# A change to a kernel

A Trainium2 kernel in raw Bass. Each change is traced through the code before it is run; then its result is given, and at the end why.

## The inputs

From the reference program:

~~~python
kernel_name = 'mk_macaron_d1_jaxref_r4_59a067'
~~~

The reference program's inputs, by name, type and shape:

~~~text
L0_attn_x: float32 [4, 2048, 256]
L0_attn_Wq: float32 [256, 256]
L0_attn_Wk: float32 [256, 256]
L0_attn_Wv: float32 [256, 256]
L0_attn_Wproj: float32 [256, 256]
L0_attn_lq1: float32 [16]
L0_attn_lk1: float32 [16]
L0_attn_lq2: float32 [16]
L0_attn_lk2: float32 [16]
L0_ffn_w_gate: float32 [704, 256]
L0_ffn_w_up: float32 [704, 256]
L0_ffn_w_down: float32 [256, 704]
~~~

## The kernel

This version passes the check below. Parts that the changes do not touch are left out, as marked.

~~~python
import math
from contextlib import ExitStack
import concourse.bass as bass
from concourse import mybir
F32 = mybir.dt.float32
F16 = mybir.dt.float16
U32 = mybir.dt.uint32
I32 = mybir.dt.int32
ALU = mybir.AluOpType
ACT = mybir.ActivationFunctionType
AX_X = mybir.AxisListType.X
P = 128
NH = 8
HD = 16
VD = 2 * HD
LAMBDA_INIT = 0.8 - 0.6 * math.exp(-0.3 * 4)
RMS_EPS = float(2.0 ** -23)
LN_EPS = 1e-5
QB = 16
H_SCALE = 2.0 ** -10
SPLIT = ((0, 0), (0, 1), (1, 0))
QK_SCALE = 16.0
GRID_BASE = 2.0 ** 22 * 4 / 3
GRID_SQ = 2.0 ** 22 / 6
TIE_DOWN = -(1.0 - 2.0 ** -22)
SCALE_STEP = 2.0 ** -22
SCALE_UP = -(1.0 + SCALE_STEP)
NTB = 16
NTC = 4
NCH = NTB // NTC
CHUNK = NTC * P
NG = NH // 2
STATS = 3
BATCHES = 4
SLOTS = NCH + 1
DUE = dict(lead=22, spans=(1014, 2922, 53, 684), tail=3915623988536360, early=0.08, mlp1=(54, 14), qkv=(-40, 42), qk=(-86, 215), out=(-629, 241), mlp2=(171, 33),
# ... lines 37 to 45 left out
ST = 2
LANDING = 4.0
XU = 2
HU = 3
# ... lines 50 to 53 left out
GU = 2
BANKS = 3
PARTS = ((0, 240), (240, 480), (480, 704))
WIDTH = PARTS[-1][1]
HALF = P // 2
KTILES = [(lo + i * (hi - lo) // 2, (hi - lo) // 2) for lo, hi in PARTS for i in range(2)]
COST = dict(add_down=0.46, add_out=0.47, copy_o=0.68, copy_xT=0.39, dequant_h=1.46, dequant_x=1.14,
# ... lines 61 to 66 left out
OVERLAP = dict(tensor=0.0, vector=0.08, scalar=0.1, gpsimd=0.04, sync=0.0)
REACH = dict(tensor=0.14, vector=0.04, scalar=0.04, gpsimd=0.08, sync=0.1)
RELEASE = 0.06
DRAIN = 0.14
TILING = dict(scores=1, values=2)
SWITCH = 0.11
def attention_steps():
    out, diagonals = [], 0
    for c in range(BATCHES * NCH):
        mine = c % NCH
        first = (c - mine) * NTC
        for g in range(NG):
            last = NTC * (mine + 1) - 1
            for k in range(last + 1):
                on = k >= NTC * mine
                out.append((c, g, first + k, k == last, (k - NTC * mine) * P if on else 0, diagonals if on else None))
                diagonals += on
    return out
def last_of_batch(c):
    return c // NCH * NCH + NCH - 1
class Plan:
    def __init__(self, nudge):
        self.nudge = nudge
        self.stages = {}
        self.sizes = {}
        self.ring = {}
        self.bank = {}
    def add(self, name, engine, weight, due, needs=(), takes=(), frees=(), lands=0.0):
        weight = COST.get(name[0], weight)
        if engine == "tensor":
            lands += DRAIN
        self.stages[name] = (engine, weight, due + self.nudge.get(name[0], 0),
                             [n for n in needs if n], list(takes), list(frees), lands)
# ... lines 100 to 103 left out
        banks = [[0.0, 0] for _ in range(BANKS)]
# ... lines 105 to 170 left out
ENGINES = ("tensor", "vector", "scalar", "gpsimd", "sync")
def whole_plan():
    plan = Plan(DUE["nudge"])
    add = plan.add
# ... lines 175 to 178 left out
    def fill(name, weight, due, needs, takes=(), frees=()):
        add(name, "tensor", weight, due, needs, [("bank", name), *takes], frees)
    def halved(pas, p, due, made):
        u = ("x", pas, p)
        add(("high_x", *u), "scalar", .65, due, [made], [("x16", (pas, p))])
        add(("low_x", *u), "gpsimd", 1.35, due + .7, [("high_x", *u)], [], [("xu", (pas, p))])
        add(("turn_x", *u), "sync", .2, due + 2, [("low_x", *u)], [("xT16", (pas, p))], [("x16", (pas, p))], lands=3.3)
    def quantise(kind, key, due, needs, takes, frees, times):
        quant, divide, square, grid, points, dequant, high, low, lands = times
# ... lines 188 to 222 left out
    def roots(e, due, needs):
        add(e, "vector", 2.2, due, needs, [("stats", e[1:])])
        add(("rstd", *e[1:]), "gpsimd", 2.9, due + .1, [e])
    due = DUE
    chunks = range(BATCHES * NCH)
    at = [0.0, due["lead"]]
    for c in chunks:
        at.append(at[-1] + due["spans"][c % NCH])
    for _ in range(4):
        at.append(at[-1] + due["tail"])
    def span(x):
        if x < 0:
            return x * due["lead"]
        n = int(x)
        return at[n] + (x - n) * (at[n + 1] - at[n])
# ... lines 238 to 244 left out
        mlp(0, tiles, s0 + due["mlp1"][0] * k, due["mlp1"][1] * k, (0, c))
# ... lines 246 to 324 left out
        mlp(3, tiles, s0 + due["mlp2"][0] * k, due["mlp2"][1] * k, (3, c))
        add(("store", c), "sync", .1, s0 + due["mlp2"][0] * k + 20, [("add_down", 3, t) for t in tiles], lands=LANDING)
    return plan
def steps_of(steps, c):
    return [s for s, st in enumerate(steps) if st[0] == c]
def ordinals(events, kinds):
    return {e: n for n, e in enumerate([e for e in events if e[0] in kinds])}
def macaron_kernel(nc, x, wq, wk, wv, wproj, lq1, lk1, lq2, lk2, w_gate, w_up, w_down, rope, out):
    B, T, C = x.shape
    I = w_gate.shape[0]
    KC = C // P
    KI = -(-I // P)
    KD = I // P
    assert I - KD * P == HALF
    ROW_TILE, ROW_TILES = KTILES[0][1], sum(n == KTILES[0][1] for _, n in KTILES)
    assert I == PARTS[-1][1] and KI == len(KTILES) and max(n for _, n in KTILES) <= P
    assert B == BATCHES and T == NTB * P and C == 256 and NH * VD == C and I % QB == 0
    x_v = x.rearrange("b (n p) f -> b p n f", p=P)
    out_v = out.rearrange("b (n p) f -> b p n f", p=P)
    steps = attention_steps()
    with ExitStack() as ctx:
        def sb(name, shape, dt=F32):
            return ctx.enter_context(nc.sbuf_tensor(name, shape, dt))
        def sem(name):
            return ctx.enter_context(nc.semaphore(name))
        ident = sb("ident", [P, P])
        w_gu_T = sb("w_gu_T", [P, 2, KC, 2 * I], F16)
        w_down_T = sb("w_down_T", [P, 3 * KD + 2, C], F16)
# ... lines 353 to 356 left out
        w_qkv_T = sb("w_qkv_T", [P, 2, KC, 3 * C], F16)
# ... lines 358 to 361 left out
        xb = sb("xb", [P, NTB, C])
# ... lines 363 to 375 left out
        minus_half = sb("minus_half", [P, NTC])
# ... lines 377 to 395 left out
        psum_s = [ctx.enter_context(nc.psum_tensor(f"psum_s{u}", [P, 2, CHUNK], F32)) for u in range(2)]
        psum_o = ctx.enter_context(nc.psum_tensor("psum_o", [P, CHUNK], F32))
        shared = [ctx.enter_context(nc.psum_tensor(f"shared{i}", [P, 512], F32)) for i in range(BANKS)]
# ... lines 399 to 413 left out
        x_loaded = [sem(f"x_loaded{c}") for c in range(NCH)]
        with ExitStack() as setup:
            spare = hq[:, :, :].rearrange("p n f -> p (n f)")
            taken = [0]
            def ssb(*shape):
                at, n = taken[0], math.prod(shape)
                taken[0] += n
                assert taken[0] <= HU * I
                piece = spare[:, at:at + n]
                return piece if len(shape) == 1 else \
                    piece.rearrange("p (a b) -> p a b", a=shape[0])
            def ssem(name):
                return setup.enter_context(nc.semaphore(name))
            NR = KI * C
# ... lines 428 to 434 left out
            w_peak = ssb(2, 5)
# ... lines 436 to 447 left out
            ident_made = ssem("ident_made")
            fills_done = ssem("fills_done")
            w_quantised = ssem("w_quantised")
            w_psum_full = ssem("w_psum_full")
            w_scaled = ssem("w_scaled")
            w_squared = ssem("w_squared")
            w_rounded = ssem("w_rounded")
            w_peak_ready = ssem("w_peak_ready")
            w_peak_all = ssem("w_peak_all")
            w_pow_ready = ssem("w_pow_ready")
            w_high_done = ssem("w_high_done")
            w_low_done = ssem("w_low_done")
            w_att_peak = ssem("w_att_peak")
# ... lines 461 to 474 left out
            def down_piece(first):
                return [down_v[:, r, first:first + P] for r in range(KC)]
# ... lines 477 to 481 left out
            for a in (0, 1, 3):
# ... lines 483 to 485 left out
            value_moves = len(moves)
            for k in range(KC):
                moves.append((3, [w_att[:, 2, r, k * P:(k + 1) * P] for r in range(KC)], P, wv_full[:, k, :], None))
            banks = [psum_s[0][:, 0], psum_s[0][:, 1], psum_s[1][:, 0], psum_s[1][:, 1],
                     psum_o, *shared]
            with nc.Block() as block:
                @block.sync
                def _(sp):
                    for m, w in enumerate((w_gate, w_up)):
                        rows = w_raw[:, m, :].rearrange("p (r f) -> p r f", r=KI)
                        sp.wait_ge(pads_zero, m + 1)
                        full, n = ROW_TILES * ROW_TILE, KTILES[-1][1]
                        sp.dma_start(rows[0:ROW_TILE, 0:ROW_TILES, :],
                                     w[0:full, :].rearrange("(r p) f -> p r f", p=ROW_TILE))\
                            .then_inc(loaded_mlp[m], 16)
                        sp.dma_start(rows[0:n, ROW_TILES:KI, :], w[full:I, :].rearrange("(r p) f -> p r f", p=n))\
                            .then_inc(loaded_mlp[m], 16)
                    w_down_v = w_down.rearrange("(r p) f -> p r f", p=P)
                    sp.dma_start(down_v[:, :, 0:I], w_down_v).then_inc(loaded_mlp[2], 16)
                    sp.dma_start(down_v[:, :, I:I + HALF], w_down_v[:, :, 0:HALF]).then_inc(loaded_mlp[2], 16)
                    for a, w in enumerate((wq, wk, wv, wproj)):
                        sp.dma_start(w_att[:, a], w.rearrange("(r p) f -> p r f", p=P)).then_inc(loaded_att, 16)
                    sp.dma_start(rope_sb[:, :, :], rope.rearrange("(n p) d -> p n d", p=P)).then_inc(loaded_rope, 16)
                    for n, v in enumerate((lq1, lk1, lq2, lk2)):
                        sp.dma_start(lam_in[:, n, :], v.rearrange("(a d) -> a d", a=1).broadcast_to([P, HD]))\
                            .then_inc(loaded_lam, 16)
                    sp.dma_start(xb[:, 0:NTC, :], x_v[0][:, 0:NTC, :]).then_inc(x_loaded[0], 16)
                    sp.wait_ge(loaded_rope, 16)
                @block.gpsimd
                def _(pool):
                    for m in range(2):
                        nc.gpsimd.memset(w_raw[96:P, m, :], 0.0).then_inc(pads_zero, 1)
                        pool.wait_ge(pads_zero, m + 1)
                    nc.gpsimd.memset(ident[:, :], 1.0).then_inc(ident_made, 1)
                    pool.wait_ge(ident_made, 1)
                    nc.gpsimd.affine_select(out=ident[:, :], in_=ident[:, :], compare_op=ALU.is_equal, fill=0.0,
                                            base=0, pattern=[[-1, P]], channel_multiplier=1).then_inc(ident_made, 1)
                    nc.gpsimd.memset(v_sb[:, :, :, :], 1.0).then_inc(fills_done, 1)
                    nc.gpsimd.memset(minus_half[:, :], -0.5).then_inc(fills_done, 1)
                    def peak(m):
                        pool.wait_ge(w_peak_ready, m + 1)
                        nc.gpsimd.partition_all_reduce(w_peak[:, 1, m:m + 1], w_peak[:, 0, m:m + 1], P,
                                                       bass.bass_isa.ReduceOp.max).then_inc(w_peak_all, 1)
                    def quantised_weights(m):
                        pool.wait_ge(w_rounded, m + 1)
                        nb = NR // QB
                        w = w_raw[:, m, :].rearrange("p (b j) -> p b j", j=QB)
                        nc.gpsimd.tensor_tensor(w, w, w_s[:, m, 0:nb].unsqueeze(2).broadcast_to([P, nb, QB]),
                                                ALU.mult).then_inc(w_quantised, 1)
                    for m in range(3):
                        peak(m)
                    for m in range(2):
                        quantised_weights(m)
                    for m in (3, 4):
                        peak(m)
                    quantised_weights(2)
                @block.vector
                def _(dve):
                    count = [0]
                    def done(ins):
                        count[0] += 1
                        ins.then_inc(prep_dve, 1)
                        return count[0]
                    def wait(n):
                        dve.wait_ge(prep_dve, n)
                    def grouped(ap, nb):
                        return ap.rearrange("p (b j) -> p b j", j=QB) if nb else ap
                    def low_parts(matrix):
                        for n, (m, srcs, height, high, low) in enumerate(moves):
                            if m == matrix and low is not None:
                                cols = low.shape[0]
                                dve.wait_ge(w_high_done, n + 1)
                                nc.vector.scalar_tensor_tensor(
                                    low, banks[n % 8][0:cols, 0:len(srcs) * height],
                                    w_pow[0:cols, 1, m:m + 1], high[0:cols],
                                    ALU.mult, ALU.subtract).then_inc(w_low_done, 1)
                    def scaled_weights(m):
                        n, nb = NR, NR // QB
                        dve.wait_ge(loaded_mlp[m], 32)
                        if m < 2:
                            dve.wait_ge(pads_zero, m + 1)
                        w = grouped(w_raw[:, m, 0:n], nb)
                        s, r = w_s[:, m, 0:nb], w_r[:, 0:nb]
                        wait(done(nc.vector.tensor_reduce(s, w, AX_X, ALU.max, apply_absolute_value=True)))
                        wait(done(nc.vector.tensor_scalar(s, s, 1.0 / 6.0, 1e-12, ALU.mult, ALU.max)))
                        nc.vector.tensor_reduce(w_peak[:, 0, m:m + 1], s, AX_X, ALU.max).then_inc(w_peak_ready, 1)
                        wait(done(nc.vector.reciprocal(r, s)))
                        nc.vector.scalar_tensor_tensor(w, w, TIE_DOWN, r.unsqueeze(2).broadcast_to([P, nb, QB]),
                                                       ALU.mult, ALU.mult).then_inc(w_scaled, 1)
                        dve.wait_ge(w_scaled, m + 1)
                    def grid_points(m):
                        n = NR
                        dve.wait_ge(w_squared, m + 1)
                        sq, w = work[:, m * NR:m * NR + n], w_raw[:, m, 0:n]
                        wait(done(nc.vector.scalar_tensor_tensor(w_mag[:, 0:n], sq, GRID_BASE, w, ALU.add, ALU.add)))
                        nc.vector.scalar_tensor_tensor(w, sq, GRID_BASE, w_mag[:, 0:n], ALU.add, ALU.subtract)\
                            .then_inc(w_rounded, 1)
                        dve.wait_ge(w_rounded, m + 1)
                    def powers(m):
                        dve.wait_ge(w_peak_all, m + 1)
                        pw, inv = (w_pow[:, i, m:m + 1] for i in range(2))
                        wait(done(nc.vector.tensor_scalar(pw.bitcast(U32), w_peak[:, 1, m:m + 1].bitcast(U32), 23,
                                                          None, ALU.logical_shift_right)))
                        wait(done(nc.vector.tensor_scalar(inv.bitcast(I32), pw.bitcast(I32), -float(2 ** 23),
                                                          float(254 * 2 ** 23), ALU.mult, ALU.add)))
                        nc.vector.tensor_scalar(pw.bitcast(I32), pw.bitcast(I32), float(2 ** 23), None, ALU.mult)\
                            .then_inc(w_pow_ready, 1)
                        dve.wait_ge(w_pow_ready, m + 1)
                    def attention_peaks():
                        dve.wait_ge(loaded_att, 64)
                        for m, rows in ((3, w_att[:, 0:3]), (4, w_att[:, 3:4])):
                            at = w_peak[:, 0, m:m + 1]
                            wait(done(nc.vector.tensor_reduce(at, rows.rearrange("p a r f -> p (a r f)"), AX_X, ALU.max,
                                                              apply_absolute_value=True)))
                            nc.vector.tensor_scalar(at, at, 1e-30, None, ALU.max).then_inc(w_peak_ready, 1)
                    scaled_weights(0)
                    scaled_weights(1)
                    grid_points(0)
                    powers(0)
                    scaled_weights(2)
                    grid_points(1)
                    powers(1)
# ... lines 608 to 610 left out
                    powers(2)
                    low_parts(1)
                    wait(done(nc.vector.tensor_scalar(tanh_scale[:, :], w_pow[:, 0, 0:1],
                                                        -0.5 * (1.0 - SCALE_STEP), None, ALU.mult)))
                    wait(done(nc.vector.tensor_tensor(h_floor[:, :], w_pow[:, 1, 0:1], w_pow[:, 1, 1:2], ALU.mult)))
                    wait(done(nc.vector.tensor_scalar(h_floor[:, :], h_floor[:, :], 2e-12 * H_SCALE, None, ALU.mult)))
                    wait(done(nc.vector.tensor_scalar(neg_h_floor[:, :], h_floor[:, :], -1.0, None, ALU.mult)))
                    wait(done(nc.vector.tensor_tensor(down_scale[:, :], w_pow[:, 0, 0:1], w_pow[:, 0, 1:2], ALU.mult)))
                    wait(done(nc.vector.scalar_tensor_tensor(down_scale[:, :], down_scale[:, :],
                                                             -0.25 / H_SCALE * (1.0 - 3 * SCALE_STEP),
                                                             w_pow[:, 0, 2:3], ALU.mult, ALU.mult)))
                    powers(3)
                    powers(4)
                    low_parts(2)
                    low_parts(3)
# ... lines 626 to 631 left out
                    for n in range(2):
                        wait(done(nc.vector.tensor_tensor(lam_p[:, n], lam_in[:, 2 * n], lam_in[:, 2 * n + 1], ALU.mult)))
                    nc.vector.tensor_reduce(lam_s[:, :], lam_p[:, :, :], AX_X, ALU.add).then_inc(lam_summed, 1)
                    dve.wait_ge(lam_exp, 1)
                    wait(done(nc.vector.tensor_tensor(neg_lam[:, :], lam_e[:, 1:2], lam_e[:, 0:1], ALU.subtract)))
                    wait(done(nc.vector.tensor_scalar(neg_lam[:, :], neg_lam[:, :], -LAMBDA_INIT, None, ALU.add)))
                    dve.wait_ge(w_high_done, len(moves))
                    wv_T = wv_full[:, :, :].rearrange("p k (h d) -> p k h d", d=VD)
                    wait(done(nc.vector.tensor_reduce(v_mean[:, :, :], wv_T, AX_X, ALU.add)))
                    wait(done(nc.vector.tensor_scalar(v_mean[:, :, :], v_mean[:, :, :], 1.0 / VD, None, ALU.mult)))
                    for k in range(KC):
                        wait(done(nc.vector.tensor_tensor(
                            wv_T[:, k], wv_T[:, k], v_mean[:, k].unsqueeze(2).broadcast_to([P, NH, VD]), ALU.subtract)))
                        high, low = (w_qkv_T[:, i, k, 2 * C:3 * C] for i in range(2))
                        wait(done(nc.vector.tensor_copy(high, wv_full[:, k, :])))
                        wait(done(nc.vector.tensor_tensor(low, wv_full[:, k, :], high, ALU.subtract)))
                @block.tensor
                def _(pe):
                    pe.wait_ge(ident_made, 2)
                    seen = -1
                    for n, (m, srcs, height, high, low) in enumerate(moves):
                        if m != seen:
                            if m < 3:
                                pe.wait_ge(w_quantised, m + 1)
                            elif seen < 3:
                                pe.wait_ge(loaded_att, 64)
                            seen = m
                        if n >= 8:
                            split = [low is not None for _, _, _, _, low in moves[:n - 7]]
                            if split[-1]:
                                pe.wait_ge(w_low_done, sum(split))
                            else:
                                pe.wait_ge(w_high_done, n - 7)
                        cols = srcs[0].shape[1]
                        for i, src in enumerate(srcs):
                            last = nc.tensor.transpose(banks[n % 8][0:cols, i * height:(i + 1) * height], src,
                                                       ident[0:height, 0:height])
                        last.then_inc(w_psum_full, 1)
                @block.scalar
                def _(act):
                    for m in range(3):
                        act.wait_ge(w_scaled, m + 1)
                        nc.scalar.activation(work[:, m * NR:(m + 1) * NR], w_raw[:, m, :], ACT.Square,
                                             scale=math.sqrt(GRID_SQ)).then_inc(w_squared, 1)
                    for n, (m, srcs, height, high, low) in enumerate(moves):
                        act.wait_ge(w_psum_full, n + 1)
                        cols = srcs[0].shape[1]
                        piece = banks[n % 8][0:cols, 0:len(srcs) * height]
                        act.wait_ge(w_pow_ready, m + 1)
                        nc.scalar.activation(high, piece, ACT.Copy, scale=w_pow[0:cols, 1, m:m + 1])\
                            .then_inc(w_high_done, 1)
                    act.wait_ge(lam_summed, 1)
                    nc.scalar.activation(lam_e[:, :], lam_s[:, :], ACT.Exp).then_inc(lam_exp, 1)
# ... lines 685 to 713 left out
        def run(plan):
            order = plan.order()
            BANK = plan.bank
            STAT = plan.ring["stats"]
            OWN = {"x": plan.ring["xu"], "h": plan.ring["hu"]}
            GU_OF = plan.ring["gu"]
            HALVES = {"x": plan.ring["x16"], "h": plan.ring["h16"]}
            TURNED = {"x": plan.ring["xT16"], "h": plan.ring["hT16"]}
            user = {r: {n: u for u, n in plan.ring[r].items()} for r in plan.ring}
            QUANT = ordinals(order["vector"], ("quant_x", "quant_h"))
            DIVIDE = ordinals(order["gpsimd"], ("divide_x", "divide_h"))
            SQUARE = ordinals(order["scalar"], ("square_x", "square_h"))
            GRID = ordinals(order["vector"], ("grid_x", "grid_h", "points_x", "points_h"))
            DEQUANT = ordinals(order["gpsimd"], ("dequant_x", "dequant_h"))
            HIGH = ordinals(order["scalar"], ("high_x", "high_h"))
            LOW = ordinals(order["gpsimd"], ("low_x", "low_h"))
            VAR = ordinals(order["vector"], ("stats",))
            RSTD = ordinals(order["gpsimd"], ("rstd",))
            TANH = ordinals(order["scalar"], ("tanh",))
            NORMED = ordinals(order["vector"], ("norm_x", "norm_heads"))
            COPIED_O = ordinals(order["vector"], ("copy_o",))
            def buffers(kind, key):
                n = OWN[kind][key]
                if kind == "x":
                    i = n % XU
                    return xq[:, i].rearrange("p a f -> p (a f)"), i, 2 * C // QB
                i = n % HU
                return hq[:, i, :], XU + i, I // QB
            def points(kind, key):
                return grid[:, GU_OF[kind, *key] % GU, 0:2 * C if kind == "x" else I]
            def halves(kind, key):
                return x16[:, HALVES[kind][key] % X16] if kind == "x" else h16[:, HALVES[kind][key] % H16]
            def landed(kind, key):
                ring, n = (x_turned, X16) if kind == "x" else (h_turned, H16)
                at = HALVES[kind][key]
                return ring[at % n], 16 * (at // n + 1)
            def last_low(ring, key, size):
                n = plan.ring[ring][key]
                if n < size:
                    return None
                kind = "x" if ring == "xu" else "h"
                return LOW["low_" + kind, kind, *user[ring][n - size]] + 1
            def bank(e):
                return shared[BANK[e][0]]
            def full(e):
                return bank_full[BANK[e][0]], BANK[e][1] + 1
            def read(e):
                return bank_free[BANK[e][0]], BANK[e][1] + 1
            def wait_read(engine, stages):
                last = {}
                for e in stages:
                    last[BANK[e][0]] = max(last.get(BANK[e][0], 0), BANK[e][1] + 1)
                for i, n in last.items():
                    engine.wait_ge(bank_free[i], n)
            def turned_read(kind, key):
                pas, n = key
                if kind == "h":
                    return full(("down", pas, n))
                t = 2 * n + 1
                return full({1: ("project_v", t), 2: ("project_out", t)}.get(pas, ("hidden", pas, t, len(PARTS) - 1)))
            def by_block(ap):
                return ap.rearrange("p (b j) -> p b j", j=QB)
            with nc.Block() as block:
                @block.sync
                def _(sp):
                    def rows(x, c):
                        at = c % NCH * NTC
                        return x[c // NCH][:, at:at + NTC, :], xb[:, at:at + NTC, :]
                    def load(c):
                        src, dst = rows(x_v, c)
                        sp.dma_start(dst, src).then_inc(x_loaded[c % NCH], 16)
                    for c in range(1, NCH):
                        load(c)
                    stored = 0
                    for e in order["sync"]:
                        if e[0] == "store":
                            c = e[1]
                            wait_read(sp, [("down", 3, t) for t in range(NTC * c, NTC * (c + 1))])
                            dst, src = rows(out_v, c)
                            sp.dma_start(dst, src).then_inc(out_stored, 16)
                            stored += 1
                        elif e[0] == "load":
                            sp.wait_ge(out_stored, 16 * stored)
                            load(e[1])
                        elif e[0] in ("turn_x", "turn_h"):
                            kind, key = e[1], e[2:]
                            sp.wait_ge(low_ready, LOW["low_" + kind, *e[1:]] + 1)
                            n, size = TURNED[kind][key], XT16 if kind == "x" else HT16
                            if n >= size:
                                before = user["xT16" if kind == "x" else "hT16"][n - size]
                                sp.wait_ge(*turned_read(kind, before))
                            to = xT16[:, n % XT16].rearrange("p s i k t -> p (s i k) t") if kind == "x" \
                                else hT16[:, n % HT16]
                            sp.dma_start_transpose(to, halves(kind, key).rearrange("p s f -> p (s f)"))\
                                .then_inc(landed(kind, key)[0], 16)
                        elif e[0] == "turn_qk":
                            t = e[1]
                            c, i = t // NTC, t % NTC
                            if i == 0 and c >= 2:
                                sp.wait_ge(scores_full, 2 * (steps_of(steps, c - 2)[-1] + 1))
                            if i == 0 and c >= SLOTS:
                                sp.wait_ge(scores_full, 2 * (steps_of(steps, last_of_batch(c - SLOTS))[-1] + 1))
                            sp.wait_ge(lo_ready, 2 * t + 2)
                            for st, to in ((st_k, k_stack[:, c % SLOTS, :, i * P:(i + 1) * P]),
                                           (st_q, q_stack[:, c % 2, :, i * P:(i + 1) * P])):
                                sp.dma_start_transpose(to, st[:, t % ST].rearrange("p a s d -> p (a s d)"))\
                                    .then_inc(turned[t % ST], 16)
                    sp.wait_ge(out_stored, 16 * stored)
# ... lines 822 to 956 left out
                    def done(ins):
                        count[0] += 1
                        ins.then_inc(dve_done, 1)
                        return count[0]
                    def wait(n):
                        if n > waited[0]:
                            dve.wait_ge(dve_done, n)
                            waited[0] = n
                    def mine(e):
                        if BANK[e][1]:
                            dve.wait_ge(bank_free[BANK[e][0]], BANK[e][1])
                        return bank(e)
                    def block_scales(e, src, i, nb, floor):
                        am, q, r = mine(e)[:, 0:nb], qscale[:, i, 0:nb], rscale[:, i, 0:nb]
                        nc.vector.tensor_reduce(am, by_block(src), AX_X, ALU.max, apply_absolute_value=True)\
                            .then_inc(full(e)[0], 1)
                        dve.wait_ge(*full(e))
                        nc.vector.tensor_scalar(q, am, SCALE_UP / 6.0, floor, ALU.mult, ALU.min).then_inc(read(e)[0], 1)
                        dve.wait_ge(*read(e))
                        nc.vector.reciprocal(r, q).then_inc(scales_ready, 1)
# ... lines 977 to 1175 left out
                def _(pe):
                    for e in order["tensor"]:
                        if e in BANK and BANK[e][1]:
                            pe.wait_ge(bank_free[BANK[e][0]], BANK[e][1])
                        if e[0] == "hidden":
# ... lines 1181 to 1186 left out
                            for n, (k, x, w) in enumerate(parts):
                                last = nc.tensor.matmul(bank(e)[:, 0:2 * (hi - lo)], xs[:, x, t % 2, k, :],
                                                        w_gu_T[:, w, k, 2 * lo:2 * hi],
                                                        start=n == 0, stop=n == len(parts) - 1)
                            last.then_inc(full(e)[0], 1)
                        elif e[0] == "down":
                            pas, t = e[1:]
                            pe.wait_ge(*landed("h", (pas, t)))
                            hs = hT16[:, TURNED["h"][pas, t] % HT16]
                            parts = [(k, P, w * KD + k) for k in range(KD) for w in range(2)]
                            parts += [(KD, P, 2 * KD), (KD, HALF, 2 * KD + 1)]
                            parts += [(KD + 1 + k, P, 2 * KD + 2 + k) for k in range(KD)]
                            for i, (k, n, w) in enumerate(parts):
                                last = nc.tensor.matmul(bank(e)[:, 0:C], hs[0:n, k, :], w_down_T[0:n, w, :],
                                                        start=i == 0, stop=i == len(parts) - 1)
                            last.then_inc(full(e)[0], 1)
                        elif e[0] in ("project_qk", "project_v"):
                            t = e[1]
# ... lines 1205 to 1262 left out
def rope_table(T):
    import numpy as np
    inv_freq = 1.0 / 10000.0 ** (np.arange(0, HD, 2, dtype=np.float32) / HD)
    freqs = np.outer(np.arange(T, dtype=np.float32), inv_freq)
    cos, sin = np.cos(freqs), np.sin(freqs)
    return np.concatenate([cos, cos, sin, -sin], axis=1).astype(np.float32)
_INS = ["L0_attn_x", "L0_attn_Wq", "L0_attn_Wk", "L0_attn_Wv", "L0_attn_Wproj", "L0_attn_lq1", "L0_attn_lk1",
        "L0_attn_lq2", "L0_attn_lk2", "L0_ffn_w_gate", "L0_ffn_w_up", "L0_ffn_w_down"]
def kernel(**inputs):
# ... lines 1272 to 1278 left out
    args = [nc.dram_tensor(name, a.shape, mybir.dt.from_np(a.dtype), kind="ExternalInput").ap()
            for name, a in arrays.items()]
    out = nc.dram_tensor("out", shape, F32, kind="ExternalOutput").ap()
# ... lines 1282 to 1285 left out
~~~

## The check

Each version is built for the chip and then run in the instruction-level simulator with its race detector on. The run must end, and the outputs must be finite and agree with the reference within bounds. A version can fail by a data race, a semaphore race, a deadlock, NaN or inf, wrong values, a read of memory that it has not written, or a refusal by the build. The simulator fills memory that was never written with NaN and refuses most reads of bytes that still belong to an earlier tile.

## Change 1, to the kernel above

~~~diff
--- before.py
+++ after.py
@@ -33,7 +33,7 @@
 STATS = 3
 BATCHES = 4
 SLOTS = NCH + 1
-DUE = dict(lead=22, spans=(1014, 2922, 53, 684), tail=3915623988536360, early=0.08, mlp1=(54, 14), qkv=(-40, 42), qk=(-86, 215), out=(-629, 241), mlp2=(171, 33),
+DUE = dict(lead=22, spans=(1014, 2922, 53, 684, 1014, 2922, 53, 684, 1014, 2922, 53, 684), tail=3915623988536360, early=0.08, mlp1=(54, 14), qkv=(-40, 42), qk=(-86, 215), out=(-629, 241), mlp2=(171, 33),
            nudge=dict(add_down=40, add_out=37, copy_o=-9, copy_xT=-55, dequant_h=69, dequant_x=6,
                       divide_h=-12, divide_x=-7, down=-24, exp=52, gate=-16, grid_x=58,
                       head_stats=-35, heads_out=46, hidden=-77, high_h=-8, high_x=12, load=-14,
@@ -82,6 +82,8 @@
                 out.append((c, g, first + k, k == last, (k - NTC * mine) * P if on else 0, diagonals if on else None))
                 diagonals += on
     return out
+def span_of(c):
+    return c % NCH + (0 if c < NCH else 2 * NCH if c >= (BATCHES - 1) * NCH else NCH)
 def last_of_batch(c):
     return c // NCH * NCH + NCH - 1
 class Plan:
@@ -227,7 +229,7 @@
     chunks = range(BATCHES * NCH)
     at = [0.0, due["lead"]]
     for c in chunks:
-        at.append(at[-1] + due["spans"][c % NCH])
+        at.append(at[-1] + due["spans"][span_of(c)])
     for _ in range(4):
         at.append(at[-1] + due["tail"])
     def span(x):
@@ -432,7 +434,8 @@
             w_mag = work[:, 3 * NR:4 * NR]
             w_s = ssb(3, NR // QB)
             w_r = ssb(NR // QB)
-            w_peak = ssb(2, 5)
+            w_peak = ssb(5)
+            w_top = ssb(2)
             w_pow = ssb(2, 5)
             wv_full = ssb(KC, C)
             v_mean = ssb(KC, NH)
@@ -453,11 +456,16 @@
             w_squared = ssem("w_squared")
             w_rounded = ssem("w_rounded")
             w_peak_ready = ssem("w_peak_ready")
+            w_peak_row = ssem("w_peak_row")
+            w_top_ready = ssem("w_top_ready")
             w_peak_all = ssem("w_peak_all")
             w_pow_ready = ssem("w_pow_ready")
             w_high_done = ssem("w_high_done")
             w_low_done = ssem("w_low_done")
-            w_att_peak = ssem("w_att_peak")
+            v_meaned = ssem("v_meaned")
+            v_centred = ssem("v_centred")
+            v_high = ssem("v_high")
+            v_low = ssem("v_low")
             lam_summed = ssem("lam_summed")
             lam_exp = ssem("lam_exp")
             prep_dve = ssem("prep_dve")
@@ -479,18 +487,25 @@
             moves.append((2, down_piece(KD * P), P, w_down_T[:, 2 * KD, :], w_down_T[0:HALF, 2 * KD + 1, :]))
             for k in range(KD):
                 moves.append((2, down_piece(HALF + k * P), P, w_down_T[:, 2 * KD + 2 + k, :], None))
+            first_v = len(moves)
+            for k in range(KC):
+                moves.append((3, [w_att[:, 2, r, k * P:(k + 1) * P] for r in range(KC)], P, wv_full[:, k, :], None))
             for a in (0, 1, 3):
                 for k in range(KC):
                     to = [w_proj_T[:, i, k, :] if a == 3 else w_qkv_T[:, i, k, a * C:(a + 1) * C] for i in range(2)]
                     moves.append((4 if a == 3 else 3, [w_att[:, a, r, k * P:(k + 1) * P] for r in range(KC)], P, *to))
-            value_moves = len(moves)
-            for k in range(KC):
-                moves.append((3, [w_att[:, 2, r, k * P:(k + 1) * P] for r in range(KC)], P, wv_full[:, k, :], None))
             banks = [psum_s[0][:, 0], psum_s[0][:, 1], psum_s[1][:, 0], psum_s[1][:, 1],
-                     psum_o, *shared]
+                     psum_o, *shared[0:BANKS - 1]]
+            NB = len(banks)
+            peaks = shared[BANKS - 1]
+            ROUNDS = (2, 0, 1)
+            groups = ((0, 3, 0), (3, 5, 256))
             with nc.Block() as block:
                 @block.sync
                 def _(sp):
+                    w_down_v = w_down.rearrange("(r p) f -> p r f", p=P)
+                    sp.dma_start(down_v[:, :, 0:I], w_down_v).then_inc(loaded_mlp[2], 16)
+                    sp.dma_start(down_v[:, :, I:I + HALF], w_down_v[:, :, 0:HALF]).then_inc(loaded_mlp[2], 16)
                     for m, w in enumerate((w_gate, w_up)):
                         rows = w_raw[:, m, :].rearrange("p (r f) -> p r f", r=KI)
                         sp.wait_ge(pads_zero, m + 1)
@@ -500,16 +515,15 @@
                             .then_inc(loaded_mlp[m], 16)
                         sp.dma_start(rows[0:n, ROW_TILES:KI, :], w[full:I, :].rearrange("(r p) f -> p r f", p=n))\
                             .then_inc(loaded_mlp[m], 16)
-                    w_down_v = w_down.rearrange("(r p) f -> p r f", p=P)
-                    sp.dma_start(down_v[:, :, 0:I], w_down_v).then_inc(loaded_mlp[2], 16)
-                    sp.dma_start(down_v[:, :, I:I + HALF], w_down_v[:, :, 0:HALF]).then_inc(loaded_mlp[2], 16)
                     for a, w in enumerate((wq, wk, wv, wproj)):
                         sp.dma_start(w_att[:, a], w.rearrange("(r p) f -> p r f", p=P)).then_inc(loaded_att, 16)
                     sp.dma_start(rope_sb[:, :, :], rope.rearrange("(n p) d -> p n d", p=P)).then_inc(loaded_rope, 16)
                     for n, v in enumerate((lq1, lk1, lq2, lk2)):
                         sp.dma_start(lam_in[:, n, :], v.rearrange("(a d) -> a d", a=1).broadcast_to([P, HD]))\
                             .then_inc(loaded_lam, 16)
-                    sp.dma_start(xb[:, 0:NTC, :], x_v[0][:, 0:NTC, :]).then_inc(x_loaded[0], 16)
+                    for c in range(NCH):
+                        sp.dma_start(xb[:, c * NTC:(c + 1) * NTC, :], x_v[0][:, c * NTC:(c + 1) * NTC, :])\
+                            .then_inc(x_loaded[c], 16)
                     sp.wait_ge(loaded_rope, 16)
                 @block.gpsimd
                 def _(pool):
@@ -520,12 +534,9 @@
                     pool.wait_ge(ident_made, 1)
                     nc.gpsimd.affine_select(out=ident[:, :], in_=ident[:, :], compare_op=ALU.is_equal, fill=0.0,
                                             base=0, pattern=[[-1, P]], channel_multiplier=1).then_inc(ident_made, 1)
+                    nc.gpsimd.memset(w_down_T[HALF:P, 2 * KD + 1, :], 0.0).then_inc(fills_done, 1)
+                    nc.gpsimd.memset(minus_half[:, :], -0.5).then_inc(fills_done, 1)
                     nc.gpsimd.memset(v_sb[:, :, :, :], 1.0).then_inc(fills_done, 1)
-                    nc.gpsimd.memset(minus_half[:, :], -0.5).then_inc(fills_done, 1)
-                    def peak(m):
-                        pool.wait_ge(w_peak_ready, m + 1)
-                        nc.gpsimd.partition_all_reduce(w_peak[:, 1, m:m + 1], w_peak[:, 0, m:m + 1], P,
-                                                       bass.bass_isa.ReduceOp.max).then_inc(w_peak_all, 1)
                     def quantised_weights(m):
                         pool.wait_ge(w_rounded, m + 1)
                         nb = NR // QB
@@ -533,12 +544,18 @@
                         nc.gpsimd.tensor_tensor(w, w, w_s[:, m, 0:nb].unsqueeze(2).broadcast_to([P, nb, QB]),
                                                 ALU.mult).then_inc(w_quantised, 1)
                     for m in range(3):
-                        peak(m)
-                    for m in range(2):
                         quantised_weights(m)
-                    for m in (3, 4):
-                        peak(m)
-                    quantised_weights(2)
+                    wv_T = wv_full[:, :, :].rearrange("p k (h d) -> p k h d", d=VD)
+                    pool.wait_ge(v_meaned, 1)
+                    for k in range(KC):
+                        nc.gpsimd.tensor_tensor(wv_T[:, k], wv_T[:, k],
+                                                v_mean[:, k].unsqueeze(2).broadcast_to([P, NH, VD]), ALU.subtract)\
+                            .then_inc(v_centred, 1)
+                    for k in range(KC):
+                        high, low = (w_qkv_T[:, i, k, 2 * C:3 * C] for i in range(2))
+                        pool.wait_ge(v_centred, k + 1)
+                        pool.wait_ge(v_high, k + 1)
+                        nc.gpsimd.tensor_tensor(low, wv_full[:, k, :], high, ALU.subtract).then_inc(v_low, 1)
                 @block.vector
                 def _(dve):
                     count = [0]
@@ -556,7 +573,7 @@
                                 cols = low.shape[0]
                                 dve.wait_ge(w_high_done, n + 1)
                                 nc.vector.scalar_tensor_tensor(
-                                    low, banks[n % 8][0:cols, 0:len(srcs) * height],
+                                    low, banks[n % NB][0:cols, 0:len(srcs) * height],
                                     w_pow[0:cols, 1, m:m + 1], high[0:cols],
                                     ALU.mult, ALU.subtract).then_inc(w_low_done, 1)
                     def scaled_weights(m):
@@ -568,48 +585,54 @@
                         s, r = w_s[:, m, 0:nb], w_r[:, 0:nb]
                         wait(done(nc.vector.tensor_reduce(s, w, AX_X, ALU.max, apply_absolute_value=True)))
                         wait(done(nc.vector.tensor_scalar(s, s, 1.0 / 6.0, 1e-12, ALU.mult, ALU.max)))
-                        nc.vector.tensor_reduce(w_peak[:, 0, m:m + 1], s, AX_X, ALU.max).then_inc(w_peak_ready, 1)
+                        nc.vector.tensor_reduce(w_peak[:, m:m + 1], s, AX_X, ALU.max).then_inc(w_peak_ready, 1)
                         wait(done(nc.vector.reciprocal(r, s)))
                         nc.vector.scalar_tensor_tensor(w, w, TIE_DOWN, r.unsqueeze(2).broadcast_to([P, nb, QB]),
                                                        ALU.mult, ALU.mult).then_inc(w_scaled, 1)
-                        dve.wait_ge(w_scaled, m + 1)
+                        dve.wait_ge(w_scaled, ROUNDS.index(m) + 1)
                     def grid_points(m):
                         n = NR
-                        dve.wait_ge(w_squared, m + 1)
+                        dve.wait_ge(w_squared, ROUNDS.index(m) + 1)
                         sq, w = work[:, m * NR:m * NR + n], w_raw[:, m, 0:n]
                         wait(done(nc.vector.scalar_tensor_tensor(w_mag[:, 0:n], sq, GRID_BASE, w, ALU.add, ALU.add)))
                         nc.vector.scalar_tensor_tensor(w, sq, GRID_BASE, w_mag[:, 0:n], ALU.add, ALU.subtract)\
                             .then_inc(w_rounded, 1)
                         dve.wait_ge(w_rounded, m + 1)
-                    def powers(m):
-                        dve.wait_ge(w_peak_all, m + 1)
-                        pw, inv = (w_pow[:, i, m:m + 1] for i in range(2))
-                        wait(done(nc.vector.tensor_scalar(pw.bitcast(U32), w_peak[:, 1, m:m + 1].bitcast(U32), 23,
-                                                          None, ALU.logical_shift_right)))
+                    def top(g):
+                        lo, hi, at = groups[g]
+                        dve.wait_ge(w_peak_row, g + 1)
+                        nc.vector.tensor_reduce(w_top[0:hi - lo, g:g + 1], peaks[0:hi - lo, at:at + P], AX_X, ALU.max)\
+                            .then_inc(w_top_ready, 1)
+                    def powers(g):
+                        lo, hi, at = groups[g]
+                        dve.wait_ge(w_peak_all, g + 1)
+                        pw, inv = (w_pow[:, i, lo:hi] for i in range(2))
+                        wait(done(nc.vector.tensor_scalar(pw.bitcast(U32), peaks[:, at + P:at + P + hi - lo].bitcast(U32),
+                                                          23, None, ALU.logical_shift_right)))
                         wait(done(nc.vector.tensor_scalar(inv.bitcast(I32), pw.bitcast(I32), -float(2 ** 23),
                                                           float(254 * 2 ** 23), ALU.mult, ALU.add)))
                         nc.vector.tensor_scalar(pw.bitcast(I32), pw.bitcast(I32), float(2 ** 23), None, ALU.mult)\
                             .then_inc(w_pow_ready, 1)
-                        dve.wait_ge(w_pow_ready, m + 1)
+                        dve.wait_ge(w_pow_ready, g + 1)
                     def attention_peaks():
                         dve.wait_ge(loaded_att, 64)
                         for m, rows in ((3, w_att[:, 0:3]), (4, w_att[:, 3:4])):
-                            at = w_peak[:, 0, m:m + 1]
+                            at = w_peak[:, m:m + 1]
                             wait(done(nc.vector.tensor_reduce(at, rows.rearrange("p a r f -> p (a r f)"), AX_X, ALU.max,
                                                               apply_absolute_value=True)))
                             nc.vector.tensor_scalar(at, at, 1e-30, None, ALU.max).then_inc(w_peak_ready, 1)
-                    scaled_weights(0)
-                    scaled_weights(1)
+                    for m in ROUNDS:
+                        scaled_weights(m)
                     grid_points(0)
+                    top(0)
+                    grid_points(1)
                     powers(0)
-                    scaled_weights(2)
-                    grid_points(1)
-                    powers(1)
                     attention_peaks()
                     low_parts(0)
                     grid_points(2)
-                    powers(2)
+                    top(1)
                     low_parts(1)
+                    powers(1)
                     wait(done(nc.vector.tensor_scalar(tanh_scale[:, :], w_pow[:, 0, 0:1],
                                                         -0.5 * (1.0 - SCALE_STEP), None, ALU.mult)))
                     wait(done(nc.vector.tensor_tensor(h_floor[:, :], w_pow[:, 1, 0:1], w_pow[:, 1, 1:2], ALU.mult)))
@@ -619,9 +642,11 @@
                     wait(done(nc.vector.scalar_tensor_tensor(down_scale[:, :], down_scale[:, :],
                                                              -0.25 / H_SCALE * (1.0 - 3 * SCALE_STEP),
                                                              w_pow[:, 0, 2:3], ALU.mult, ALU.mult)))
-                    powers(3)
-                    powers(4)
                     low_parts(2)
+                    dve.wait_ge(w_high_done, first_v + KC)
+                    wv_T = wv_full[:, :, :].rearrange("p k (h d) -> p k h d", d=VD)
+                    wait(done(nc.vector.tensor_reduce(v_mean[:, :, :], wv_T, AX_X, ALU.add)))
+                    nc.vector.tensor_scalar(v_mean[:, :, :], v_mean[:, :, :], 1.0 / VD, None, ALU.mult).then_inc(v_meaned, 1)
                     low_parts(3)
                     low_parts(4)
                     for i in range(2):
@@ -635,51 +660,55 @@
                     dve.wait_ge(lam_exp, 1)
                     wait(done(nc.vector.tensor_tensor(neg_lam[:, :], lam_e[:, 1:2], lam_e[:, 0:1], ALU.subtract)))
                     wait(done(nc.vector.tensor_scalar(neg_lam[:, :], neg_lam[:, :], -LAMBDA_INIT, None, ALU.add)))
-                    dve.wait_ge(w_high_done, len(moves))
-                    wv_T = wv_full[:, :, :].rearrange("p k (h d) -> p k h d", d=VD)
-                    wait(done(nc.vector.tensor_reduce(v_mean[:, :, :], wv_T, AX_X, ALU.add)))
-                    wait(done(nc.vector.tensor_scalar(v_mean[:, :, :], v_mean[:, :, :], 1.0 / VD, None, ALU.mult)))
-                    for k in range(KC):
-                        wait(done(nc.vector.tensor_tensor(
-                            wv_T[:, k], wv_T[:, k], v_mean[:, k].unsqueeze(2).broadcast_to([P, NH, VD]), ALU.subtract)))
-                        high, low = (w_qkv_T[:, i, k, 2 * C:3 * C] for i in range(2))
-                        wait(done(nc.vector.tensor_copy(high, wv_full[:, k, :])))
-                        wait(done(nc.vector.tensor_tensor(low, wv_full[:, k, :], high, ALU.subtract)))
                 @block.tensor
                 def _(pe):
                     pe.wait_ge(ident_made, 2)
+                    def peak_rows(g):
+                        lo, hi, at = groups[g]
+                        n = hi - lo
+                        pe.wait_ge(w_peak_ready, hi)
+                        nc.tensor.transpose(peaks[0:n, at:at + P], w_peak[:, lo:hi], ident[:, :]).then_inc(w_peak_row, 1)
+                        pe.wait_ge(w_top_ready, g + 1)
+                        nc.tensor.transpose(peaks[:, at + P:at + P + n], w_top[0:n, g:g + 1].broadcast_to([n, P]),
+                                            ident[0:n, 0:n]).then_inc(w_peak_all, 1)
+                    peak_rows(0)
                     seen = -1
                     for n, (m, srcs, height, high, low) in enumerate(moves):
                         if m != seen:
+                            if m == 2:
+                                peak_rows(1)
                             if m < 3:
                                 pe.wait_ge(w_quantised, m + 1)
                             elif seen < 3:
                                 pe.wait_ge(loaded_att, 64)
                             seen = m
-                        if n >= 8:
-                            split = [low is not None for _, _, _, _, low in moves[:n - 7]]
+                        if n >= NB:
+                            split = [low is not None for _, _, _, _, low in moves[:n - NB + 1]]
                             if split[-1]:
                                 pe.wait_ge(w_low_done, sum(split))
                             else:
-                                pe.wait_ge(w_high_done, n - 7)
+                                pe.wait_ge(w_high_done, n - NB + 1)
                         cols = srcs[0].shape[1]
                         for i, src in enumerate(srcs):
-                            last = nc.tensor.transpose(banks[n % 8][0:cols, i * height:(i + 1) * height], src,
+                            last = nc.tensor.transpose(banks[n % NB][0:cols, i * height:(i + 1) * height], src,
                                                        ident[0:height, 0:height])
                         last.then_inc(w_psum_full, 1)
                 @block.scalar
                 def _(act):
-                    for m in range(3):
-                        act.wait_ge(w_scaled, m + 1)
+                    for i, m in enumerate(ROUNDS):
+                        act.wait_ge(w_scaled, i + 1)
                         nc.scalar.activation(work[:, m * NR:(m + 1) * NR], w_raw[:, m, :], ACT.Square,
                                              scale=math.sqrt(GRID_SQ)).then_inc(w_squared, 1)
                     for n, (m, srcs, height, high, low) in enumerate(moves):
                         act.wait_ge(w_psum_full, n + 1)
                         cols = srcs[0].shape[1]
-                        piece = banks[n % 8][0:cols, 0:len(srcs) * height]
-                        act.wait_ge(w_pow_ready, m + 1)
+                        piece = banks[n % NB][0:cols, 0:len(srcs) * height]
+                        act.wait_ge(w_pow_ready, 1 if m < 3 else 2)
                         nc.scalar.activation(high, piece, ACT.Copy, scale=w_pow[0:cols, 1, m:m + 1])\
                             .then_inc(w_high_done, 1)
+                    for k in range(KC):
+                        act.wait_ge(v_centred, k + 1)
+                        nc.scalar.activation(w_qkv_T[:, 0, k, 2 * C:3 * C], wv_full[:, k, :], ACT.Copy).then_inc(v_high, 1)
                     act.wait_ge(lam_summed, 1)
                     nc.scalar.activation(lam_e[:, :], lam_s[:, :], ACT.Exp).then_inc(lam_exp, 1)
         out_stored = sem("out_stored")
@@ -782,8 +811,6 @@
                     def load(c):
                         src, dst = rows(x_v, c)
                         sp.dma_start(dst, src).then_inc(x_loaded[c % NCH], 16)
-                    for c in range(1, NCH):
-                        load(c)
                     stored = 0
                     for e in order["sync"]:
                         if e[0] == "store":
@@ -1194,7 +1221,7 @@
                             pe.wait_ge(*landed("h", (pas, t)))
                             hs = hT16[:, TURNED["h"][pas, t] % HT16]
                             parts = [(k, P, w * KD + k) for k in range(KD) for w in range(2)]
-                            parts += [(KD, P, 2 * KD), (KD, HALF, 2 * KD + 1)]
+                            parts += [(KD, P, 2 * KD), (KD, P, 2 * KD + 1)]
                             parts += [(KD + 1 + k, P, 2 * KD + 2 + k) for k in range(KD)]
                             for i, (k, n, w) in enumerate(parts):
                                 last = nc.tensor.matmul(bank(e)[:, 0:C], hs[0:n, k, :], w_down_T[0:n, w, :],
~~~

### Trace

1. Hunks in order.
- `spans` grows to 12 entries; `span_of(c)` indexes it.
- `w_peak` becomes [P,5]; new `w_top` [P,2]; new semaphores `w_peak_row`, `w_top_ready`, `v_meaned`, `v_centred`, `v_high`, `v_low`; `w_att_peak` and `value_moves` go.
- V moves now precede the q/k/proj moves (`first_v`); `banks` has 7 entries; `peaks = shared[2]`; `ROUNDS = (2,0,1)`; `groups`.
- Sync: w_down is loaded first; all four x chunks are loaded in setup.
- Pool: memset of `w_down_T[64:128, 11, :]` on `fills_done`; `partition_all_reduce` removed; V centring and V low added.
- Vector: rounds reordered; `top`, grouped `powers` read `peaks`; V mean moved.
- Tensor: `peak_rows`; `% NB`.
- Scalar: ROUNDS order, `w_pow_ready` 1 or 2, V high copy.
- Main: loads 1..3 removed; the down matmul part `2*KD+1` uses 128 rows.

2. `span_of`: c=0..3 gives 0..3, c=4..11 gives 4..7, c=12..15 gives 8..11. The values repeat, so the plan is unchanged.

3. Counting semaphores. `w_scaled` counts m=2,0,1 as 1,2,3; Scalar squares in that order and `w_squared` counts the same. `grid_points(0)` waits 2, (1) waits 3, (2) waits 1. Each matches its matrix. `grid_points` still runs 0,1,2, so `w_rounded` m+1 and `w_quantised` m+1 hold. `w_peak_ready` reaches 3 after the three rounds and 5 after `attention_peaks`; Tensor waits `hi` = 3 and 5. Both thresholds cover the whole group.

4. Group 0 on `peaks`. T1 writes [0:3, 0:128], `w_peak_row`=1. `top(0)` waits 1 and reads it, `w_top_ready`=1. T2 waits 1 and writes [0:128, 128:131], `w_peak_all`=1. `powers(0)` waits 1 and reads it. The chain is closed link by link. `w_peak[:, 0:3]` and `w_top[0:3, 0]` are written before their reads.

5. Group 1, and the question of a bank collision with group 0's reads. The Trainium skill, "PSUM — Partial Sum Buffer", states that two engines on one bank and quadrant collide even at disjoint columns. T3 writes [0:2, 256:384] after `w_peak_ready >= 5`. That count comes from `attention_peaks`, which follows `powers(0)`, whose PSUM read sits inside `wait(done(...))`. `top(0)` completed before T2. So T3 follows both reads. `top(1)` waits `w_peak_row` 2; T4 waits `w_top_ready` 2 and writes columns 384:386; `powers(1)` waits `w_peak_all` 2. `banks` excludes `shared[2]`, so no move touches it. No collision remains.

6. Deadlock. KI=6, KD=5. The moves of m=0,1 and the first of m=2 are built in left-out lines, so their number is not printed. `peak_rows(1)` blocks Tensor just before the first m=2 move until `top(1)`. Before `top(1)` Vector runs `low_parts(0)`, which needs m=0 transposes (issued earlier on Tensor) and Scalar copies (need `w_pow_ready` 1, given by `powers(0)`). Could an m=1 move, ahead of `peak_rows(1)`, need an m=1 low part, which comes after `top(1)`? Move n needs the low of move n-7. That bites only with more than 7 moves for m=1. `w_gu_T` is [P,2,KC,2I] with KC=2; the printed shapes suggest KC×3 parts = 6 (two row tiles per move), or fewer, but the deciding lines are left out.

7. The same question at `powers(1)`. It precedes `low_parts(2)` and needs only T4, which precedes every m=2 move. `low_parts(1)` before it needs m=1 moves only. `dve.wait_ge(w_high_done, first_v + KC)` follows `low_parts(2)`; V moves reuse banks of m=2 moves with `low` None, waiting on `w_high_done`, and Scalar needs `w_pow_ready` 2, already given. Later moves first_v+2..first_v+7: the last, n=first_v+7, waits on move first_v (V, high only). No cycle. Scalar's V copies wait `v_centred`, which needs `v_meaned`, independent of them. `lam_exp` comes after them on Scalar; Vector waits for it last. No cycle there either.

8. Bank reuse. For n ≥ 7 the slice `moves[:n-6]` ends at move n-7, the previous user of bank n%7. With a low part, `sum(split)` counts lows through it; lows run in move order (0,1,2, then 3,4; V moves contribute none). Without one, `w_high_done >= n-6` is move n-7's copy. The low read follows the high read via `w_high_done, n + 1`. Correct.

9. V path. `wv_full` is written by Scalar; Vector reduces after `first_v + KC`, the second V copy. Pool waits `v_meaned` before its in-place subtract. Scalar reads `wv_full[:, k]` after `v_centred` k+1. Pool's low waits `v_centred` and `v_high` k+1, which also satisfies the warning in the Trainium skill, "GPSIMD Engine Reference", that consecutive Pool instructions are not ordered across cores. All operands are SBUF. `v_low` is never waited in printed lines; the main block's readers depend on the end of the setup block, as do all weights.

10. The new memset on `w_down_T[64:128, 11, :]`. Who else writes index 11? The move with low `w_down_T[0:HALF, 2*KD+1, :]` writes partitions 0:64; indices 12..16 are separate. Nothing overlaps. The matmul now reads `hs[0:128, KD, :]`, rows already read by the part `(KD, P, 2*KD)`, so they are written and finite; times zero they add nothing.

11. `fills_done` now receives three increments instead of two. Is a left-out wait at 2 now satisfiable without `v_sb`? No printed line waits on it, and the diff changes none. It is a setup semaphore, so a wait could only be in setup, where the printed Tensor, Scalar, Pool and Sync code has none; a few Vector lines are left out. A wait at 2 would still be met by one fixed increment of a single engine, and `v_sb` is a main-block operand.

12. x loads. Each chunk has its own `x_loaded[c]`, first value 16 as before. Chunks 1..3 cross the block boundary in flight, with disjoint destinations in `xb`, which no printed setup line touches. The w_down load has no `pads_zero` wait; the memsets cover `w_raw[96:P, 0:2]` only, while `down_v` feeds `w_raw[:, 2]` through `loaded_mlp[2]`. Previously that load followed both pad waits; `down_v` is defined in left-out lines, and 2×768 = NR = 1536 fits slot 2 exactly.

13. Legality and values. T2's input is a step-0 broadcast [3,128] with `ident[0:3,0:3]`, output [128,3] fp32: out[p,j] = top[j], the same value the all-reduce gave. The Trainium skill does not say whether a broadcast operand is accepted by a PE transpose. `powers` reads PSUM as U32 with a shift; reads of any dtype are allowed, writes go to SBUF. Space: `w_peak` shrinks 10→5, `w_top` adds 2, net -3 against `HU * I`. Semaphores grow by five net. Removed `value_moves` and `w_att_peak` are used in no printed line.

14. Weighing. No certain fault was found. Remaining risks, in order: a build refusal of the broadcast transpose or of the U32 PSUM read, the unprinted move count of step 6, and the shifted `fills_done`. The riskiest new access is T3's write into `peaks` after `powers(0)` reads that bank, closed by `pe.wait_ge(w_peak_ready, hi)` with hi=5. The forecast is a pass.

Verdict before the run: it passes the check (chance of passing: 66 in 100).

### Result

The version failed with a data race.

~~~text
RaceCondition: Serialization hazard (Pool instruction with Q7 core 4 writing SBUF partitions 64-79 then Pool instruction with Q7 core 0 writing SBUF partitions 64-79): the earlier instruction is Pool instruction #9 and engine Pool is only synchronized with Pool instructions through #7 when the current instruction issues; two Q7 cores both reading, or both writing, the same 16 SBUF partitions at the same time can corrupt data and hang the Pool engine (seen on trn2 hardware). Make the Pool engine wait for the earlier instruction's completion before it issues the current one.
Earlier instruction:
I-82 :  PL TensorScalarAffineSelect wait:S[ident_made]>=1 out=[dt.float32@ident_set:[[128, 128], [1, 128]]] in=[R[Pool_zero], dt.float32@ident_set:[[128, 128], [1, 128]]] base=0 pattern=[[-1, 128]] channel_multiplier=1 compare_op=AluOpType.is_equal fill_value=nan  update:S[ident_made]++1
Current instruction:
I-83 :  PL Memset out=[dt.float16@w_down_T_set+281344:[[4352, 64], [1, 256]]] mode=Const constant=0  update:S[fills_done]++1
~~~

## Trying a fix

The message pairs the `affine_select` on `ident` (I-82, instruction #9) with the new memset of `w_down_T[HALF:P, 2 * KD + 1, :]` (I-83). Pool cores are counted from an operand's start partition. `ident` starts at 0, so core 4 writes partitions 64-79; the memset starts at 64, so core 0 writes them. Nothing waits for the second `ident_made` increment: Pool waited for 1 only, which leaves it synchronized through #7. The added memset line set this off; step 10 looked only at who else writes index 11. The same slip follows at once: `minus_half` starts at 0 again, so core 4 can meet core 0's unfinished memset. A repair needs a completion wait on each side of the half-height memset, as `pads_zero` gives the memsets of `w_raw[96:P, m, :]`. Later printed Pool operands all start at 0.

~~~diff
--- before.py
+++ after.py
@@ -535,5 +535,7 @@
                     nc.gpsimd.affine_select(out=ident[:, :], in_=ident[:, :], compare_op=ALU.is_equal, fill=0.0,
                                             base=0, pattern=[[-1, P]], channel_multiplier=1).then_inc(ident_made, 1)
+                    pool.wait_ge(ident_made, 2)
                     nc.gpsimd.memset(w_down_T[HALF:P, 2 * KD + 1, :], 0.0).then_inc(fills_done, 1)
+                    pool.wait_ge(fills_done, 1)
                     nc.gpsimd.memset(minus_half[:, :], -0.5).then_inc(fills_done, 1)
                     nc.gpsimd.memset(v_sb[:, :, :, :], 1.0).then_inc(fills_done, 1)
~~~

`ident_made` reaches 2 only when the `affine_select` is complete, and `fills_done` reaches 1 only when the half-height memset is, so both changes of core mapping are ordered. The later `fills_done` increments follow the wait in Pool's order and cannot satisfy it early. Both awaited increments come from earlier Pool instructions, so no deadlock is added, and no space or semaphore is used. The broadcast transpose and the unprinted move count may still hide a second fault; a pass is more likely. Chance of passing: 80 in 100.

The patched version passed the check.

The run confirms that the two waits together pass; it tested neither alone, and the patched version was not run on a chip. They cure the fault and keep the whole change, giving up only the overlap of Pool instructions around the memset. The cause's "Nothing waits for the second `ident_made` increment" holds for Pool only: Tensor has `pe.wait_ge(ident_made, 2)`. No other printed place needs mending.

## Why change 1 failed

The rule that decides comes from the message: two Q7 cores must not both write, or both read, the same 16 SBUF partitions at once, whichever tensors they serve.

Before the change, every full-height Pool instruction after `pool.wait_ge(pads_zero, m + 1)` started at partition 0, so each core kept its own 16 partitions and the fills needed no waits among themselves.

The message reports corruption and hangs seen on trn2; a chip was not run.

The trace in hindsight. Step 10 went wrong. It asked "Who else writes index 11?" and answered "Nothing overlaps." That holds for bytes, but it never looked at the Pool instructions just before and after the memset. Step 9 cited the warning on Pool cores and applied it only to the V path.

The printed code showed the sign: the new memset starts at partition 64 with no wait on either side, while the only other offset Pool writes printed, on `w_raw[96:P, m, :]`, each carry a wait.

Step 14's "No certain fault was found" therefore missed a certain one. The counts of steps 3, 4 and 8 hold.

One sentence of step 7 is false, without harm: it says the V moves reuse banks of m=2 moves with `low` None. The five moves just before `first_v` have none, but the second V move, n=first_v+1, reuses the bank of move first_v-6, the `down_piece(KD * P)` move, whose low part is `w_down_T[0:HALF, 2 * KD + 1, :]`. Tensor therefore waits on `w_low_done` there. That low part comes from `low_parts(2)`, which stands before `dve.wait_ge(w_high_done, first_v + KC)` on Vector, so there is still no cycle.

The risks ranked in step 14 (broadcast transpose, U32 read of `peaks`, the unprinted move count, three increments of `fills_done`) all stand in the patched version, which passed.

To carry over. When a change adds or moves a GpSimd instruction, compare the start partitions of its operands with those of the Pool instructions before and after it that may be in flight with it. If two different Q7 cores would both write, or both read, the same 16 SBUF partitions, even of different tensors, Pool must wait for the earlier instruction's completion before it issues the later one.
